# A change to a kernel

A Trainium2 kernel in Tile for eight cores. Each change is traced through the code before it is run; then its result is given, and at the end why.

## The inputs

From the reference program:

~~~python
kernel_name = 'mk_adj_preln_d2_adj_r2_31dd20'
~~~

The reference program's inputs, by name, type and shape, before any split over the cores:

~~~text
x: bfloat16 [5120, 64]
adj: bfloat16 [5120, 5120]
L0_gnn_W_u: bfloat16 [64, 64]
L0_gnn_diag_u: bfloat16 [2048]
L0_gnn_par_u: bfloat16 [2]
L0_gnn_W_i: bfloat16 [64, 64]
L0_gnn_diag_i: bfloat16 [3072]
L0_gnn_par_i: bfloat16 [2]
L0_gnn_ln_gamma: bfloat16 [64]
L0_gnn_ln_beta: bfloat16 [64]
L1_gnn_weight: bfloat16 [4, 64, 64]
L1_gnn_bias: bfloat16 [64]
~~~

## The kernel

This version passes the check below.

~~~python
from concourse import bass, mybir
from concourse.masks import make_identity
F32 = mybir.dt.float32
BF16 = mybir.dt.bfloat16
AF = mybir.ActivationFunctionType
ALU = mybir.AluOpType
ET = mybir.EngineType
EPS = 1e-5
GROUPS = [list(range(8))]
ROWS8 = ("core_a", "core_b", "hbm")
def input_shard_spec():
    return {"adj": (ROWS8, None), "x": (ROWS8, None)}
def kernel(tc, ins, outs):
    nc = tc.nc
    adj, x, out = ins["adj"], ins["x"], outs[0]
    with (
        tc.sbuf_pool(name="sb", bufs=1) as sb,
        tc.sbuf_pool(name="wk", bufs=3) as wk,
        tc.psum_pool(name="ps", bufs=1) as ps,
    ):
        def bank(k, shape, dt=F32):
            return ps.tile(shape, dt, name=f"bank{k}", tag=f"b{k}")
        trecv = [sb.tile([128, 8, 64], BF16, name=f"trecv{q}") for q in range(5)]
        tfull = [sb.tile([128, 8, 64], BF16, name=f"tfull{q}") for q in range(5)]
        zf = [[sb.tile([128, 8, 64], BF16, name=f"zf{s}_{i}") for i in range(5)] for s in range(3)]
        of = [sb.tile([32, 8, 4, 64], BF16, name=f"of{r}") for r in range(5)]
        shared = [t[:] for t in trecv + tfull + zf[0] + zf[1] + zf[2] + of]
        idb = sb.tile([128, 128], BF16, name="idb")
        x_sb = sb.tile([128, 5, 64], BF16, name="x_sb")
        wui = sb.tile([128, 64], BF16, name="wui")
        dcat = sb.tile([40, 128], BF16, name="dcat")
        par = sb.tile([128, 2, 2], BF16, name="par")
        gam = sb.tile([128, 64], BF16, name="gam")
        bet = sb.tile([128, 64], BF16, name="bet")
        bia = sb.tile([128, 64], BF16, name="bia")
        wl = sb.tile([64, 4, 64], BF16, name="wl")
        w1 = ins["L1_gnn_weight"]
        nat = [[sb.tile([128, 1024], BF16, name=f"nat{q}_{i}")[:] for i in range(5)] for q in range(5)]
        loads = []
        def load(q, i):
            dma = nc.sync.dma_start(out=nat[q][i], in_=adj[i * 128:(i + 1) * 128, q * 1024:(q + 1) * 1024])
            if len(loads) >= 3:
                info = mybir.DependencyInfo(mybir.DependencyClass.Sync, mybir.DependencyReason.DATA)
                tc.add_manual_dep(dma.ins, loads[max(len(loads) - 4, 0)].ins.name, info, reason="short queue of loads")
            loads.append(dma)
        with tc.manual_schedule(engines={ET.SP, ET.Activation, ET.DVE, ET.Pool}):
            nc.vector.memset(idb[:], 0.0)
            warm = sb.tile([128, 512], BF16, name="warm")
            nc.vector.memset(warm[:], 0.0)
            eps = sb.tile([128, 1], F32, name="eps")
            nc.vector.memset(eps[:], EPS)
            kind = sb.tile([128, 40], BF16, name="kind")
            nc.vector.memset(kind[:], 0.0)
            nc.vector.memset(kind[0:64, 0:16], 1.0)
            nc.vector.memset(kind[64:128, 16:40], 1.0)
            user = sb.tile([128, 40], F32, name="user")
            nc.vector.memset(user[:, 0:16], 1.0)
            nc.vector.memset(user[:, 16:40], 0.0)
            cv = nc.vector.partition_id()
            early = sb.tile([128, 1], BF16, name="early")
            nc.vector.tensor_copy(out=early[:], in_=warm[:, bass.ds(cv, 1)])
            make_identity(nc, idb[:], nomemset=True)
            nc.gpsimd.dma_start(out=wui[0:64, :], in_=ins["L0_gnn_W_u"][:, :])
            nc.gpsimd.dma_start(out=wui[64:128, :], in_=ins["L0_gnn_W_i"][:, :])
            nc.gpsimd.dma_start(out=dcat[16:40, :], in_=ins["L0_gnn_diag_i"][:].rearrange("(m p) -> m p", p=128))
            root = sb.tile([128, 1], F32, name="root")
            nc.scalar.activation(root[:], eps[:], AF.Sqrt)
            nc.sync.dma_start(out=x_sb[:], in_=x[:, :].rearrange("(i p) f -> p i f", p=128))
            load(0, 0)
            load(0, 1)
            nc.sync.dma_start(out=par[:, 0, :], in_=ins["L0_gnn_par_u"][:].partition_broadcast(128))
            nc.sync.dma_start(out=par[:, 1, :], in_=ins["L0_gnn_par_i"][:].partition_broadcast(128))
            load(0, 2)
            nc.sync.dma_start(out=dcat[0:16, :], in_=ins["L0_gnn_diag_u"][:].rearrange("(m p) -> m p", p=128))
            load(0, 3)
            load(0, 4)
            for q in range(1, 5):
                for i in range(5):
                    load(q, i)
            nc.sync.dma_start(out=bet[:], in_=ins["L0_gnn_ln_beta"][:].partition_broadcast(128))
            nc.sync.dma_start(out=gam[:], in_=ins["L0_gnn_ln_gamma"][:].partition_broadcast(128))
            nc.sync.dma_start(out=bia[:], in_=ins["L1_gnn_bias"][:].partition_broadcast(128))
        with (
            tc.collective(replica_groups=GROUPS, shared_outs=shared, sems=21) as cc,
            tc.manual_schedule(engines={ET.PE, ET.DVE, ET.Activation, ET.Pool}),
        ):
            sems = iter(cc.sems)
            def sender(dsts):
                s, left, total = next(sems), list(dsts), [0]
                def send(dst, src, **pat):
                    total[0] += cc.remote_dma_broadcast_einops(dst, src, remote_sem=s, **pat)
                    left.pop()
                    if not left:
                        cc.wait_inc(s, total[0], acquire=list(dsts))
                return send
            def senders(tiles, *sizes):
                out, k = [], 0
                for n in sizes:
                    out += [sender([t[:] for t in tiles[k:k + n]])] * n
                    k += n
                return out
            send_t = senders(trecv, 1, 1, 2, 1)
            send_f = senders(tfull, 1, 1, 2, 1)
            send_z = [senders(zf[0], 1, 1, 1, 1, 1), senders(zf[1], 1, 2, 2), senders(zf[2], 3, 2)]
            send_o = senders(of, 2, 2, 1)
            AG = dict(repeat="R p f -> S p R f")
            wp = bank(7, [128, 512])
            for _ in range(6):
                nc.tensor.matmul(wp[:], lhsT=warm[:, 0:128], rhs=warm[:], start=True, stop=True)
            at = {}
            ntr = [0]
            class Transposes:
                def __init__(self, k, to=None):
                    self.q, self.r = k // 5, k % 5
                    self.pt = bank(2 + ntr[0] % 3 if to is None else to, [128, 8, 128], BF16)
                    ntr[0] += 1
                def part(self, ds):
                    for d in ds:
                        nc.tensor.transpose(self.pt[:, d, :], nat[self.q][self.r][:, d * 128:(d + 1) * 128], idb[:])
                def copy(self, eng):
                    dst = at[self.q, self.r] = sb.tile([128, 8, 128], BF16, name=f"at{self.q}_{self.r}")
                    if eng == "a":
                        nc.scalar.copy(
                            out=dst[:].rearrange("p d n -> p (d n)").bitcast(F32),
                            in_=self.pt[:].rearrange("p d n -> p (d n)").bitcast(F32),
                        )
                    else:
                        nc.vector.tensor_copy(out=dst[:], in_=self.pt[:])
            def transposes(k, eng, evacuate=True, to=None):
                tr = Transposes(k, to)
                tr.part(range(8))
                if not evacuate:
                    return lambda: tr.copy(eng)
                tr.copy(eng)
            mv = sb.tile([128, 5, 2], F32, name="mv0")
            st = sb.tile([128, 5, 6], F32, name="st0")
            xr = [sb.tile([128, 2, 64], BF16, name=f"xr{i}") for i in range(5)]
            rs = sb.tile([128, 5], F32, name="rs0")
            cf = sb.tile([128, 2], F32, name="cf")
            cfd = sb.tile([128, 1], F32, name="cfd")
            cfr = sb.tile([128, 5], F32, name="cfr")
            sc = sb.tile([128, 5], F32, name="sc")
            hbs = [sb.tile([128, 64], BF16, name=f"hb{i}") for i in range(5)]
            et = [sb.tile([128, 64], BF16, name=f"e{i}") for i in range(5)]
            e = [t[:] for t in et]
            TILES = (range(0, 2), range(2, 5))
            hT = [sb.tile([128, len(g), 128], BF16, name=f"hT{k}") for k, g in enumerate(TILES)]
            hTp = [bank(5 + k, [128, len(g), 128], BF16) for k, g in enumerate(TILES)]
            hwp = {}
            def e_center(k):
                for i in TILES[k]:
                    nc.vector.bn_stats(st[:, i, :], x_sb[:, i, :])
                for i in TILES[k]:
                    nc.vector.bn_aggr(mv[:, i, :], st[:, i, :])
                for i in TILES[k]:
                    nc.vector.tensor_scalar(
                        out=xr[i][:], in0=x_sb[:, i, :].unsqueeze(1).to_broadcast([128, 2, 64]), scalar1=mv[:, i, 0:1], scalar2=0.0,
                        op0=ALU.subtract, op1=ALU.max,
                    )
            def e_transpose(k):
                for j, i in enumerate(TILES[k]):
                    nc.tensor.transpose(hTp[k][:, j, :], xr[i][:].rearrange("p a f -> p (a f)"), idb[:])
            def e_evacuate(k):
                nc.scalar.copy(out=hT[k][:].bitcast(F32), in_=hTp[k][:].bitcast(F32))
            def e_weight(k):
                hwp[k] = bank(7 - 2 * k, [128, len(TILES[k]), 64])
                for j, i in enumerate(TILES[k]):
                    nc.tensor.matmul(hwp[k][:, j, :], lhsT=hT[k][:, j, :], rhs=wk5[:, i, :], start=True, stop=True)
            def e_add(k):
                for j, i in enumerate(TILES[k]):
                    nc.vector.scalar_tensor_tensor(
                        out=e[i], in0=hwp[k][:, j, :], scalar=sc[:, i:i + 1], in1=hbs[i][:],
                        op0=ALU.mult, op1=ALU.add,
                    )
            wk5 = sb.tile([128, 5, 64], BF16, name="wk5")
            dT = bank(1, [128, 40], BF16)
            tb, tps = {}, {}
            def tpart(k):
                q, r = k // 5, k % 5
                if r == 0:
                    tps[q] = bank(q % 2, [128, 8, 64])
                for d in range(8):
                    nc.tensor.matmul(
                        tps[q][:, d, :], lhsT=nat[q][r][:, d * 128:(d + 1) * 128], rhs=e[r],
                        start=(r == 0 and d == 0), stop=(r == 4), skip_group_check=True,
                    )
                if r == 4:
                    tb[q] = sb.tile([128, 8, 64], BF16, name=f"tb{q}")
                    nc.scalar.copy(out=tb[q][:], in_=tps[q][:])
            e_center(0)
            copy0 = transposes(0, "a", evacuate=False)
            e_transpose(0)
            e_center(1)
            nc.scalar.activation(rs[:], mv[:, :, 1], AF.Sqrt, bias=eps[:], scale=1.0)
            e_evacuate(0)
            copy0()
            copy1 = transposes(1, "a", evacuate=False)
            e_transpose(1)
            e_evacuate(1)
            copy1()
            nc.vector.reciprocal(rs[:], rs[:])
            for i in range(5):
                nc.gpsimd.tensor_tensor(
                    out=hbs[i][:], in0=xr[i][:, 0, :], in1=rs[:, i:i + 1].to_broadcast([128, 64]), op=ALU.mult
                )
            nc.vector.tensor_tensor(out=cf[:], in0=par[:, :, 0], in1=par[:, :, 1], op=ALU.mult)
            nc.vector.tensor_tensor(out=cfd[:], in0=cf[:, 0:1], in1=cf[:, 1:2], op=ALU.subtract)
            nc.vector.tensor_scalar(
                out=cfr[:], in0=user[:, bass.ds(cv * 5, 5)], scalar1=cfd[:], scalar2=cf[:, 1:2], op0=ALU.mult, op1=ALU.add
            )
            for k, g in enumerate(TILES):
                n, to = len(g), slice(g[0], g[-1] + 1)
                nc.vector.tensor_tensor(
                    out=wk5[:, to, :], in0=wui[:].unsqueeze(1).to_broadcast([128, n, 64]),
                    in1=kind[:, bass.ds(cv * 5 + g[0], n)].unsqueeze(2).to_broadcast([128, n, 64]), op=ALU.mult,
                )
                if k == 0:
                    nc.vector.tensor_tensor(out=cfr[:], in0=cfr[:], in1=rs[:], op=ALU.mult)
            nc.tensor.transpose(dT[:], dcat[:], idb[0:40, 0:40])
            nc.vector.tensor_tensor(out=sc[:], in0=dT[:, bass.ds(cv * 5, 5)], in1=cfr[:], op=ALU.mult)
            e_weight(0)
            transposes(2, "a")
            e_weight(1)
            e_add(0)
            e_add(1)
            tpart(0)
            tpart(1)
            transposes(3, "a")
            tpart(2)
            tpart(3)
            base = sb.tile([128, 5, 64], F32, name="base")
            gamn = sb.tile([128, 64], F32, name="gamn")
            mb = sb.tile([128, 5], F32, name="mb")
            wst = sb.tile([128, 4, 64], BF16, name="wst")
            nc.vector.memset(wst[64:128, :, :], 0.0)
            w0s = [sb.tile([128, 128], BF16, name=f"w0_{r}") for r in range(5)]
            for r in range(5):
                nc.vector.memset(w0s[r][:, 64:128], 0.0)
            def norm_constants():
                nc.vector.scalar_tensor_tensor(
                    out=base[:], in0=base[:], scalar=-1.0, in1=bet[:].unsqueeze(1).to_broadcast([128, 5, 64]),
                    op0=ALU.mult, op1=ALU.subtract,
                )
                nc.scalar.activation(gamn[:], gam[:], AF.Copy, scale=-1.0)
                nc.vector.tensor_reduce(out=mb[:], in_=base[:], op=ALU.add, axis=mybir.AxisListType.X)
                nc.vector.tensor_scalar(out=mb[:], in0=mb[:], scalar1=1.0 / 64, scalar2=None, op0=ALU.mult)
                for r in range(5):
                    nc.gpsimd.tensor_tensor(
                        out=base[:, r, :], in0=base[:, r, :], in1=mb[:, r:r + 1].to_broadcast([128, 64]), op=ALU.subtract
                    )
            def cheb_constants():
                nc.scalar.activation(wst[0:64, 0, :], wl[:, 3, :], AF.Copy, scale=-4.0)
                nc.scalar.activation(wst[0:64, 1, :], wl[:, 2, :], AF.Copy, scale=-2.0)
                nc.vector.scalar_tensor_tensor(
                    out=wst[0:64, 2, :], in0=wl[:, 3, :], scalar=3.0, in1=wl[:, 1, :], op0=ALU.mult, op1=ALU.subtract
                )
                nc.vector.tensor_tensor(out=wst[0:64, 3, :], in0=wl[:, 2, :], in1=wl[:, 0, :], op=ALU.subtract)
            def tsend(q):
                send_t[q](trecv[q][:], tb[q][:], rearrange="R p S f -> S p R f")
            tms = [sb.tile([128, 64], BF16, name=f"tm{q}") for q in range(5)]
            def tfsend(q):
                send_f[q](tfull[q][:], tms[q][:], **AG)
            def tsum(q):
                with nc.allow_low_precision("sum in fp32, result used as bf16"):
                    op = nc.vector.tensor_reduce(
                        out=tms[q][:], in_=trecv[q][:].rearrange("p s f -> p f s"), op=ALU.add,
                        axis=mybir.AxisListType.X,
                    )
                tfsend(q)
                return op
            HB = [5, 6, 2, 3, 4]
            hps = {}
            def hcell(q, r, ds=range(8)):
                if r not in hps:
                    hps[r] = bank(HB[r], [128, 64])
                for d in ds:
                    nc.tensor.matmul(
                        hps[r][:], lhsT=at[q, r][:, d, :], rhs=tfull[q][:, d, :],
                        start=(q == 0 and d == 0), stop=(q == 4 and d == 7),
                    )
            transposes(4, "a")
            tpart(4)
            for i in range(5):
                nc.gpsimd.tensor_tensor(out=base[:, i, :], in0=x_sb[:, i, :], in1=hbs[i][:], op=ALU.add)
            for k in range(5, 20):
                tpart(k)
                transposes(k, "av"[k % 2])
            late = sb.tile([128, 1], BF16, name="late")
            tpart(20)
            transposes(20, "a")
            tpart(21)
            nc.gpsimd.tensor_copy(out=late[:], in_=nat[4][1][:, 0:1])
            for q in range(4):
                tsend(q)
            tsum(0)
            tpart(22)
            transposes(21, "a")
            tpart(23)
            tr22 = Transposes(22)
            tr22.part(range(0, 4))
            tpart(24)
            tsend(4)
            after_sum = tsum(1)
            dma = nc.sync.dma_start(out=wl[:], in_=w1.rearrange("k i o -> i k o"))
            info = mybir.DependencyInfo(mybir.DependencyClass.Sync, mybir.DependencyReason.DATA)
            tc.add_manual_dep(dma.ins, after_sum.ins.name, info, reason="the exchange of t goes first")
            tr22.part(range(4, 8))
            tr22.copy("a")
            transposes(23, "a")
            tsum(2)
            transposes(24, "a", to=1)
            tsum(3)
            hcell(0, 0)
            hcell(0, 1)
            tsum(4)
            norm_constants()
            cheb_constants()
            for q, r in ((0, 2), (0, 3), (1, 0), (0, 4), (1, 1), (2, 0), (3, 0)):
                hcell(q, r)
            x1n = [sb.tile([128, 64], F32, name=f"x1n_{r}") for r in range(5)]
            s1s = [sb.tile([128, 64], F32, name=f"s1_{r}") for r in range(5)]
            wT = [sb.tile([128, 128], BF16, name=f"wT{r}") for r in range(5)]
            ps3 = [sb.tile([128, 64], BF16, name=f"p3_{r}") for r in range(5)]
            gs = [sb.tile([128, 3, 64], F32, name=f"g{r}") for r in range(5)]
            xb = [sb.tile([128, 64], F32, name=f"xb{r}") for r in range(5)]
            sth = [sb.tile([128, 6], F32, name=f"sth{r}") for r in range(5)]
            mvh = [sb.tile([128, 2], F32, name=f"mvh{r}") for r in range(5)]
            rs_h = [sb.tile([128, 1], F32, name=f"rsh{r}") for r in range(5)]
            us = [sb.tile([128, 1], F32, name=f"us{r}") for r in range(5)]
            mean_x = [sb.tile([128, 1], F32, name=f"mx{r}") for r in range(5)]
            sq = [sb.tile([128, 64], F32, name=f"sq{r}") for r in range(5)]
            vx = [sb.tile([128, 1], F32, name=f"vx{r}") for r in range(5)]
            rs_x = [sb.tile([128, 1], F32, name=f"rsx{r}") for r in range(5)]
            def h_stats(r):
                nc.vector.bn_stats(sth[r][:], hps[r][:])
            def h_aggr(r):
                nc.vector.bn_aggr(mvh[r][:], sth[r][:])
            def h_sqrt(r):
                nc.scalar.activation(rs_h[r][:], mvh[r][:, 1:2], AF.Sqrt, bias=eps[:], scale=1.0)
            def h_recip(r):
                nc.vector.reciprocal(rs_h[r][:], rs_h[r][:])
            def scaled_h(r):
                nc.vector.scalar_tensor_tensor(
                    out=s1s[r][:], in0=hps[r][:], scalar=mvh[r][:, 0:1], in1=gamn[:], op0=ALU.subtract, op1=ALU.mult,
                    accum_out=us[r][:],
                )
            def minus_x1(r):
                nc.vector.scalar_tensor_tensor(
                    out=x1n[r][:], in0=s1s[r][:], scalar=rs_h[r][:], in1=base[:, r, :], op0=ALU.mult, op1=ALU.add
                )
            def x_mean(r):
                nc.vector.scalar_tensor_tensor(
                    out=mean_x[r][:], in0=us[r][:], scalar=1.0 / 64, in1=rs_h[r][:], op0=ALU.mult, op1=ALU.mult
                )
            def second_relu(r):
                nc.vector.tensor_scalar(
                    out=w0s[r][:, 0:64], in0=x1n[r][:], scalar1=mean_x[r][:], scalar2=0.0, op0=ALU.subtract, op1=ALU.min
                )
            def x_square(r):
                nc.scalar.activation(
                    sq[r][:], x1n[r][:], AF.Square, bias=mean_x[r][:], scale=-1.0, accum_out=vx[r][:]
                )
            def x_sqrt(r):
                nc.scalar.activation(rs_x[r][:], vx[r][:], AF.Sqrt, bias=eps[:], scale=1.0 / 64)
            def x_recip(r):
                nc.vector.reciprocal(rs_x[r][:], rs_x[r][:])
            def w_transpose(r):
                pt = bank(7, [128, 128], BF16)
                nc.tensor.transpose(pt[:], w0s[r][:], idb[:])
                nc.scalar.copy(out=wT[r][:].bitcast(F32), in_=pt[:].bitcast(F32))
            def w_weight(r):
                if r % 2 == 0:
                    pws[r] = pws[r + 1] = bank((0, 1, 7)[r // 2], [128, 2, 4, 64])
                pw = pws[r][:, r % 2, :, :]
                nc.tensor.matmul(
                    pw.rearrange("p k o -> p (k o)"), lhsT=wT[r][:], rhs=wst[:].rearrange("p k o -> p (k o)"),
                    start=True, stop=True, skip_group_check=True,
                )
                nc.scalar.activation(ps3[r][:], pw[:, 0, :], AF.Copy, scale=rs_x[r][:])
                send_z[0][r](zf[0][r][:], ps3[r][:], **AG)
            pws = {}
            def w_rest(r):
                nc.scalar.activation(gs[r][:], pws[r][:, r % 2, 1:4, :], AF.Copy, scale=rs_x[r][:])
            def rest(r):
                nc.vector.scalar_tensor_tensor(
                    out=xb[r][:], in0=gs[r][:, 2, :], scalar=mb[:, r:r + 1], in1=x1n[r][:], op0=ALU.subtract, op1=ALU.subtract
                )
                nc.vector.tensor_tensor(out=xb[r][:], in0=xb[r][:], in1=bia[:], op=ALU.add)
            def hcells(r, qs):
                for q in qs:
                    hcell(q, r)
            hcell(4, 0)
            h_stats(0)
            h_aggr(0)
            h_sqrt(0)
            scaled_h(0)
            h_recip(0)
            minus_x1(0)
            x_mean(0)
            hcells(1, range(2, 5))
            h_stats(1)
            second_relu(0)
            x_square(0)
            h_aggr(1)
            h_sqrt(1)
            scaled_h(1)
            hcells(2, range(1, 5))
            hcell(1, 3)
            x_sqrt(0)
            w_transpose(0)
            h_stats(2)
            h_recip(1)
            h_aggr(2)
            x_recip(0)
            h_sqrt(2)
            minus_x1(1)
            x_mean(1)
            hcell(2, 3)
            hcell(3, 3)
            w_weight(0)
            x_square(1)
            x_sqrt(1)
            scaled_h(2)
            second_relu(1)
            h_recip(2)
            minus_x1(2)
            x_mean(2)
            hcell(4, 3)
            hcell(1, 4)
            hcell(2, 4, range(0, 4))
            w_transpose(1)
            h_stats(3)
            x_recip(1)
            second_relu(2)
            h_aggr(3)
            x_square(2)
            hcell(2, 4, range(4, 8))
            hcell(3, 4)
            hcell(4, 4, range(0, 4))
            w_weight(1)
            h_sqrt(3)
            scaled_h(3)
            hcell(4, 4, range(4, 8))
            h_stats(4)
            h_aggr(4)
            h_recip(3)
            scaled_h(4)
            minus_x1(3)
            x_mean(3)
            w_transpose(2)
            x_sqrt(2)
            h_sqrt(4)
            x_recip(2)
            second_relu(3)
            h_recip(4)
            x_square(3)
            def block_of(i, c):
                m = 5 * c + i
                return m // 8, m % 8
            BANKS = [[5, 6, 2, 3, 4], [0, 1, 7, 5, 6], [2, 3, 4, 0, 1]]
            acc = [[None] * 5 for _ in range(3)]
            def cell(s, r, i, first, last):
                for k in range(8):
                    q, d = block_of(i, k)
                    nc.tensor.matmul(
                        acc[s][r][:], lhsT=at[q, r][:, d, :], rhs=zf[s][i][:, k, :],
                        start=(first and k == 0), stop=(last and k == 7),
                    )
            def done(s, r):
                if s < 2:
                    v = wk.tile([128, 64], BF16, name="v", tag="v")
                    nc.vector.tensor_tensor(out=v[:], in0=acc[s][r][:], in1=gs[r][:, s, :], op=ALU.add)
                    send_z[s + 1][r](zf[s + 1][r][:], v[:], **AG)
                    return
                o = wk.tile([128, 64], BF16, name="o", tag="o")
                nc.vector.tensor_tensor(out=o[:], in0=acc[2][r][:], in1=xb[r][:], op=ALU.add)
                send_o[r](of[r][:], o[:], repeat="R (p a) f -> S p R a f", sizes={"a": 4})
                for k in {1: (0, 1), 3: (2, 3), 4: (4,)}.get(r, ()):
                    nc.sync.dma_start(
                        out=out[:, :].rearrange("(c i p a) f -> i p c (a f)", i=5, p=32, a=4)[k],
                        in_=of[k][:].rearrange("p c a f -> p c (a f)"),
                    )
            ORDERS = (
                [(r, 0) for r in range(5)] + [(r, 1) for r in range(4)] + [(r, 2) for r in range(3)] + [(4, 1)]
                + [(r, 3) for r in range(3)] + [(3, 2)] + [(r, 4) for r in range(3)] + [(3, 3), (3, 4), (4, 2), (4, 3), (4, 4)],
                [(r, i) for i in range(5) for r in range(3)] + [(r, i) for r in range(3, 5) for i in range(5)],
                [(r, i) for i in range(3) for r in range(3)] + [(r, i) for r in range(3) for i in (3, 4)]
                + [(r, i) for r in range(3, 5) for i in range(5)],
            )
            beside = {
                (0, 3): lambda: (w_weight(2), minus_x1(4), x_mean(4), second_relu(4), x_sqrt(3)),
                (0, 6): lambda: (w_transpose(3), x_square(4), x_sqrt(4), x_recip(3)),
                (0, 8): lambda: (w_weight(3), x_recip(4)),
                (0, 9): lambda: w_transpose(4),
                (0, 11): lambda: (w_weight(4), [w_rest(r) for r in range(5)]),
                (1, 6): lambda: [rest(r) for r in range(5)],
            }
            for s, order in enumerate(ORDERS):
                seen = {}
                for n, (r, i) in enumerate(order):
                    if (s, n) in beside:
                        beside[s, n]()
                    if acc[s][r] is None:
                        acc[s][r] = bank(BANKS[s][r], [128, 64])
                    seen[r] = seen.get(r, 0) + 1
                    cell(s, r, i, seen[r] == 1, seen[r] == 5)
                    if seen[r] == 5:
                        done(s, r)
~~~

## The check

Each version is built for the chip and then run in the instruction-level simulator with its race detector on. The run must end, and the outputs must be finite and agree with the reference within bounds. A version can fail by a data race, a semaphore race, a deadlock, NaN or inf, wrong values, a read of memory that it has not written, or a refusal by the build. The simulator fills memory that was never written with NaN and refuses most reads of bytes that still belong to an earlier tile. Tile gives a tile its slot at its first write; tiles of one tag take their slots in the order in which the code first writes them, while other ready work may be reordered; a deadlock over slots is found when the kernel is built.

## Change 1, to the kernel above

~~~diff
--- before.py
+++ after.py
@@ -445,15 +445,14 @@
             h_aggr(4)
             h_recip(3)
             scaled_h(4)
+            x_recip(2)
             minus_x1(3)
             x_mean(3)
             w_transpose(2)
             x_sqrt(2)
             h_sqrt(4)
-            x_recip(2)
             second_relu(3)
             h_recip(4)
-            x_square(3)
             def block_of(i, c):
                 m = 5 * c + i
                 return m // 8, m % 8
@@ -488,7 +487,7 @@
                 + [(r, i) for r in range(3, 5) for i in range(5)],
             )
             beside = {
-                (0, 3): lambda: (w_weight(2), minus_x1(4), x_mean(4), second_relu(4), x_sqrt(3)),
+                (0, 3): lambda: (w_weight(2), x_square(3), minus_x1(4), x_mean(4), second_relu(4), x_sqrt(3)),
                 (0, 6): lambda: (w_transpose(3), x_square(4), x_sqrt(4), x_recip(3)),
                 (0, 8): lambda: (w_weight(3), x_recip(4)),
                 (0, 9): lambda: w_transpose(4),
~~~

### Trace

1. The diff, in its order.
 - Hunk 1a: `x_recip(2)` moves from after `h_sqrt(4)` to just after `scaled_h(4)`. It is a DVE op on `rs_x[2]`, a [128, 1] F32 tile of pool `sb`.
 - Hunk 1b: `x_square(3)` leaves the straight-line part. It is an Activation op that reads `x1n[3]` and `mean_x[3]` and writes `sq[3]` and `vx[3]`.
 - Hunk 2: `x_square(3)` enters `beside[(0, 3)]`, between `w_weight(2)` and `minus_x1(4)`.
 - No bank, tag, semaphore, shape or tile is added.

2. Hunk 1a, the operands. `x_recip(r)` is `nc.vector.reciprocal(rs_x[r][:], rs_x[r][:])`: in place, so it reads `rs_x[2]` before it writes it. The producer is `nc.scalar.activation(rs_x[r][:], vx[r][:], AF.Sqrt, bias=eps[:], scale=1.0 / 64)` in `x_sqrt(r)`.
 - Question: has any line written `rs_x[2]` before the new place?
 - The uses of that list are `x_sqrt`, `x_recip`, and the scale reads in `w_weight` and `w_rest`. Only the first two write.
 - The calls before the new place are, for row 0, `x_sqrt(0)` then `x_recip(0)`, and for row 1, `x_sqrt(1)` then `x_recip(1)`. For row 2 only `x_square(2)` has been called, and it writes `vx[2]`, not `rs_x[2]`.
 - The first `x_sqrt(2)` now stands after `w_transpose(2)`, four calls below `x_recip(2)`. No printed line writes these bytes under that name first.

3. Could scheduling put the square root first after all?
 - Dependencies are taken from the order in which the code accesses the tile. The reciprocal is the earlier access, so the later `x_sqrt(2)` is a writer that must wait for it, not a producer for it. Both engines are in `tc.manual_schedule(engines={ET.PE, ET.DVE, ET.Activation, ET.Pool})`, so each keeps its written order.
 - Every schedule therefore has the read before the write.

4. Could the bytes hold an older legal value?
 - `rs_x` is `[sb.tile([128, 1], F32, name=f"rsx{r}") for r in range(5)]` in a pool with `bufs=1`, with a separate name per row and no second allocation of `rsx2` printed. The tile's first write is the reciprocal's own output, so its input is 128 never-written words, which the simulator holds as NaN.
 - That is a read of unwritten memory.

5. What follows if the run continued? `x_sqrt(2)` overwrites the reciprocal's result with sqrt(vx/64 + eps). No second `x_recip(2)` exists: the beside table has only `x_recip(3)` and `x_recip(4)`.
 - `w_weight(2)` at (0, 3) would then scale `ps3[2]` by the standard deviation, and `w_rest(2)` would scale `gs[2]` the same way. The NaN would not survive, but row 2 would be multiplied where it should be divided.
 - This wrong-value fault is real and comes later than step 4.

6. Does the reversed pair form a wait cycle?
 - On DVE, the reciprocal has no producer to wait for. The ops ahead of it, `h_recip(3)` and `scaled_h(4)`, need `h_sqrt(3)` and `hps[4]`, both issued earlier. On Activation, `x_sqrt(2)` waits for `vx[2]` and for the DVE reciprocal.
 - Neither waits on something behind it, so there is no deadlock. The same edge orders the write after the read, so there is no race on `rs_x[2]`.

7. Hunks 1b and 2, `x_square(3)`.
 - Its inputs come from `minus_x1(3)` and `x_mean(3)`, both still before the `ORDERS` loop. Its output `vx[3]` is first read by `x_sqrt(3)`.
 - Is that read still behind it? The lambda's tuple evaluates left to right: `w_weight(2)`, `x_square(3)`, `minus_x1(4)`, `x_mean(4)`, `second_relu(4)`, `x_sqrt(3)`. The square is traced before the root.
 - Both run on Activation; the Trainium skill's Bass-independent engine notes do not let queue order alone stand for visibility, but the tracked dependency on `vx[3]` supplies the wait.
 - `x_recip(3)` is at (0, 6), after `x_sqrt(3)`, and `w_weight(3)` at (0, 8) reads the reciprocal. Row 3 stays right.

8. New neighbours of the moved square. Before it on Activation is the `ps3[2]` scaling in `w_weight(2)`, which needs the matmul on `wT[2]`, copied by the earlier `w_transpose(2)`. `sq[3]` and `vx[3]` have their own names, so nothing is overwritten. This closes cleanly.

9. Forecast. The move of `x_square(3)` is only a reordering in time. The move of `x_recip(2)` puts an in-place reciprocal ahead of the sole producer of its input, on every schedule. The read of the never-written `rs_x[2]` is met first; the unreciprocated scale of row 2 would show only if that read were let through. The version is expected to fail as a read of unwritten memory.

Verdict before the run: it reads memory that it has not written, or goes out of bounds (chance of passing: 2 in 100).

### Result

The version read memory that it had not written, or went out of bounds.

~~~text
concourse.bass_interp.WorkerFailure: Worker process crashed during simulation: 1 (exit code 1), 2 (exit code 1), 3 (exit code 1), 4 (exit code 1), 5 (exit code 1), 6 (exit code 1), 7 (exit code 1), 8 (exit code 1)
Worker 1 raised RuntimeError: Attempt to read data for sbuf tensor rsx2_1013 (id: 213) accessed memory that's uninitialized
(The other workers' errors are in this exception's `raised`, and on stderr.)
~~~

## Trying a fix

Steps 2 to 4 of the trace found this fault. The message's `rsx2_1013` is `rs_x[2]`: `x_recip(2)`, called right after `scaled_h(4)`, reads it before its only producer `x_sqrt(2)`. The repair must put that square root ahead of the reciprocal; `x_square(2)`, its source, is already called earlier.

~~~diff
--- before.py
+++ after.py
@@ -446,9 +446,9 @@
             h_recip(3)
             scaled_h(4)
+            x_sqrt(2)
             x_recip(2)
             minus_x1(3)
             x_mean(3)
             w_transpose(2)
-            x_sqrt(2)
             h_sqrt(4)
             second_relu(3)
~~~

`x_sqrt(2)` now writes `rs_x[2]` from `vx[2]`, which `x_square(2)` has filled, and the early `x_recip(2)` inverts it once before `w_weight(2)`. On Activation the root only passes the copy in `w_transpose(2)`; it waits for nothing behind it, so no cycle arises. `x_square(3)` stays ahead of `x_sqrt(3)` in its tuple. No tile, bank or count changes, so little risk remains. Chance of passing: 96 in 100.

The patched version passed the check.

The run confirms that with `x_sqrt(2)` ahead the read of `rs_x[2]` finds written data and row 2 agrees with the reference; the patched version was not run on a chip. The patch cures the fault and keeps both moves of the change. It gives up the place of the copy in `w_transpose(2)`, now behind the root on Activation. By the code, directly after `x_square(2)` would be another place for the root (not run).

## Why change 1 failed

Tile derives dependencies from the order in which accesses are written, so a writer placed after a reader only waits for that reader. In the starting kernel `x_sqrt(2)` stood before `x_recip(2)`, which protected these lines. By the code a chip would be harmed too (not run): `w_weight(2)` and `w_rest(2)` would scale by the deviation instead of its inverse.

The trace in hindsight. Step 2 decided it, by listing the writers of `rs_x[2]`; step 3 closed off a rescue by reordering, and step 4 an older legal value.

The result confirms step 4: the simulator stops at the uninitialized read. The second fault, in step 5, the scale of row 2 left uninverted, was therefore not reached. The patched version does not have it, because `x_recip(2)` there follows `x_sqrt(2)`. The moved `x_square(3)` stays in the patched version, whose pass agrees with steps 7 and 8.

To carry over. When a call that reads a tile, in place or not, is moved, find the call that writes the value it is meant to read and confirm it still comes earlier in the code: Tile orders conflicting accesses as written and does not move a later writer ahead of the read.
